# A change to a kernel

A Trainium2 kernel in raw Bass for eight cores. Each change is traced through the code before it is run; then its result is given, and at the end why.

## The inputs

From the reference program:

~~~python
kernel_name = 'mk_adaln_d1_jaxref_1024_23f766'
def setup_inputs(seed: int = 0):
    np.random.seed(seed)
    _w = jnp.asarray
    def _L0_attn_setup():
        import jax, jax.numpy as jnp
        import numpy as np
        DIM = 1024
        B, T = (4, 8192)
        key = jax.random.key(seed)
        ks = jax.random.split(key, 5)
        scale = 1.0 / np.sqrt(DIM)
        x = jax.random.normal(ks[0], (B, T, DIM), dtype=jnp.float32)
        w_in = jax.random.uniform(ks[1], (DIM, DIM), jnp.float32, -scale, scale)
        b_in = jax.random.uniform(ks[2], (DIM,), jnp.float32, -scale, scale)
        a = jnp.zeros((DIM,), jnp.float32)
        b = jnp.ones((DIM,), jnp.float32)
        w_out = jax.random.uniform(ks[3], (DIM, DIM), jnp.float32, -scale, scale)
        b_out = jax.random.uniform(ks[4], (DIM,), jnp.float32, -scale, scale)
        return {'x': x, 'w_in': w_in, 'b_in': b_in, 'a': a, 'b': b, 'w_out': w_out, 'b_out': b_out}
    _L0_attn_in = _L0_attn_setup()
    def _L0_ffn_setup():
        import jax, jax.numpy as jnp
        import numpy as np
        D_MODEL = 1024
        key = jax.random.key(seed)
        k_x, k_w, k_a1, k_a2 = jax.random.split(key, 4)
        x = jax.random.normal(k_x, (4, 2048, D_MODEL), dtype=jnp.float32)
        weight = jax.random.normal(k_w, (D_MODEL, D_MODEL), dtype=jnp.float32) * 0.02
        aux_weight1 = jax.random.normal(k_a1, (D_MODEL, D_MODEL), dtype=jnp.float32) * 0.02
        aux_weight2 = jax.random.normal(k_a2, (D_MODEL, D_MODEL), dtype=jnp.float32) * 0.02
        bias = jnp.zeros((D_MODEL,), dtype=jnp.float32)
        return {'x': x, 'weight': weight, 'aux_weight1': aux_weight1, 'aux_weight2': aux_weight2, 'bias': bias}
    _L0_ffn_in = _L0_ffn_setup()
    _L0_c = _w((lambda *s: np.random.randn(*s).astype(np.float32) * 0.05)(16, 1024))
    _L0_wmod = _w((lambda *s: np.random.randn(*s).astype(np.float32) * 0.05)(1024, 6 * 1024) * (1024 ** -0.5))
    _d = {
        "L0_attn_x": _L0_attn_in["x"],
        "L0_attn_w_in": _L0_attn_in["w_in"],
        "L0_attn_b_in": _L0_attn_in["b_in"],
        "L0_attn_a": _L0_attn_in["a"],
        "L0_attn_b": _L0_attn_in["b"],
        "L0_attn_w_out": _L0_attn_in["w_out"],
        "L0_attn_b_out": _L0_attn_in["b_out"],
        "L0_ffn_weight": _L0_ffn_in["weight"],
        "L0_ffn_aux_weight1": _L0_ffn_in["aux_weight1"],
        "L0_ffn_aux_weight2": _L0_ffn_in["aux_weight2"],
        "L0_ffn_bias": _L0_ffn_in["bias"],
        "L0_c": _L0_c,
        "L0_wmod": _L0_wmod,
    }
    _x0 = _d["L0_attn_x"]
    _d["L0_attn_x"] = jax.random.normal(jax.random.fold_in(jax.random.key(seed), 1), (16, 4096, 1024), dtype=_x0.dtype)
    del _x0
    return _d
~~~

## The kernel

This version passes the check below. Parts that the changes do not touch are left out, as marked.

~~~python
import contextlib
import numpy as np
import concourse.bass as bass
import concourse.mybir as mybir
from concourse.bass_utils import run_bass_kernel_spmd
F32 = mybir.dt.float32
BF16 = mybir.dt.bfloat16
AF = mybir.ActivationFunctionType
ALU = mybir.AluOpType
# ... lines 10 to 20 stand in the diff
O_SLOT = [0, 1, 2, 1, 0, 1, 2, 1]
W_AFTER = {3: 0, 4: 4, 5: 5, 6: 6, 7: 7, 8: 8, 9: 12}
O_AFTER = {3: 2, 4: 3, 5: 6, 6: 7, 7: 10}
W_QUAD = [0, 2, 3, 1, 0]
O_QUAD = [0, 2, 1, 3]
C_QUAD = [0, 2, 3, 1]
PREP_O = [0, 5, 6, 2, 1, 3, 4]
PREP_Q = [0, 3, 2, 3, 3, 0, 2]
# ... lines 29 to 38 stand in the diff
    return 2 * k + 3 if t == 3 and k + 2 < NCH else None
MOD_AFTER = {4: 0, 5: 1, 6: 2, 7: 3, 8: 4, 9: 5, 10: 6, 12: 7, 13: 8, 14: 9, 15: 10}
# ... lines 41 to 47 stand in the diff
    return 12 * n + 4 * i + m + 1
EV22, EV12, EV11 = 0, 1, 2
CP1, CP2, CP5 = 0, 1, 2
def build_program():
    nc = bass.Bass("TRN2", target_bir_lowering=False)
    x_h = nc.dram_tensor("x", [NCH, 4, 128, 4, 512], F32, kind="ExternalInput").ap()
    xt_h = nc.dram_tensor("xt", [NCH, 2, 128, 4, 1024], F32, kind="ExternalInput").ap()
# ... lines 55 to 63 left out
    out_h = nc.dram_tensor("out", [NCH, 4, 128, 4, 512], F32, kind="ExternalOutput").ap()
    ws_d = nc.dram_tensor("ws_d", [3, 7, 128, 2, 4, 512], BF16).ap()
    mr_d = nc.dram_tensor("mr_d", [2, 4, 512], F32).ap()
    with contextlib.ExitStack() as stp:
        def sb(name, shape, dt=F32):
            return stp.enter_context(nc.sbuf_tensor(name, shape, dt))
        def sem(name):
            return stp.enter_context(nc.semaphore(name))
        XA = sb("XA", [128, 4, 4, 512])
        YB = sb("YB", [128, 4, 4, 512])
        XC = sb("XC", [128, 4, 4, 512])
# ... lines 75 to 77 left out
        XR = sb("XR", [128, 4, 512])
        SQ = sb("SQ", [128, 2, 4, 512])
# ... lines 80 to 87 left out
        MOD = sb("MOD", [128, 48, 2])
# ... lines 89 to 95 left out
        Z = [stp.enter_context(nc.psum_tensor(f"z{i}", [128, 512], F32)) for i in range(4)]
        W = [stp.enter_context(nc.psum_tensor(f"w{i}", [128, 512], F32)) for i in range(4)]
        OST = [SS[:].rearrange("p a b c -> p (a b) c").bitcast(BF16),
               SQ[:, 0].bitcast(BF16)]
        WU = [XR[:, 0:2, :].rearrange("p a (b c) -> p (a b) c", c=128),
              XR[:, 2:4, :].rearrange("p a (b c) -> p (a b) c", c=128)]
# ... lines 102 to 128 left out
        s_ev = sem("s_ev")
        s_c21 = sem("s_c21")
        s_scan = sem("s_scan")
        s_tanh = sem("s_tanh")
        s_acc = [sem(f"s_acc{i}") for i in range(3)]
# ... lines 134 to 139 stand in the diff
        s_tk = sem("s_tk")
        s_sq = sem("s_sq")
        s_su = sem("s_su")
        s_stat = sem("s_stat")
        s_row = sem("s_row")
        s_b3 = sem("s_b3")
        s_b4 = sem("s_b4")
        s_vr = sem("s_vr")
        s_sd = sem("s_sd")
        s_rs = sem("s_rs")
# ... lines 150 to 164 stand in the diff
            return NCH - 1 if l == LN_LAST else (l - 2) // 2
        def xt_buf(K, h):
            return 1 if K < 2 else h
# ... lines 168 to 174 stand in the diff
                return 0 if k == 0 else 2 * k - 1
            return LN_LAST if k == NCH - 1 else 2 * k + 2
        def res_scale(n, i, m):
            t, k = SEQ[n]
# ... lines 179 to 182 left out
            if t == 2:
                return MOD[:, 16 + ct, b:b + 1], GAB[:, ct, b:b + 1]
            return 1.0, vecs[:, 4, ct:ct + 1]
        def md_bank(g):
            if g < 11:
                p = [q for q in MOD_AFTER if MOD_AFTER[q] == g][0]
                return Z[2:4] if p % 4 in (2, 3) else W[2:4]
            return Z[2:4] if g in MOD_GAP else W[2:4]
        def x2_ready(eng, k, i):
            if i == 3:
                eng.wait_ge(s_add, k + 1)
            else:
                eng.wait_ge(s_acc[i], 16 * (k + 1))
        def sync_program(sy):
            def raw_load(j):
                if j >= 3:
                    sy.wait_ge(s_wlo, j - 2)
                src = (a1_h if j < 5 else wt_h)[W_QUAD[j % 5]]
                sy.dma_start(out=SV[:, j % 3], in_=src).then_inc(s_rw[j % 3], 16)
            def prep_out(w, e):
                z = 7 * w + e
                sy.wait_ge(s_plo, z + 1)
                sy.dma_start(out=ws_d[w, PREP_O[e]].rearrange("p h k c -> p (h k c)"),
                             in_=OST[z % 2].rearrange("p a c -> p (a c)")
                             ).then_inc(s_po[z % 2], 16)
            def weight_load(q):
                if q >= 7 * NG:
                    return
                n, o = q // 7, q % 7
                g = SEQ[n][0] - 1
                if q < 3:
                    sy.wait_ge(s_mm, 4 * (13 + q) + 4)
                else:
                    sy.wait_ge(s_mm, mm_cnt((q - 3) // 7, (q - 3) % 7, 3))
                if o == 0 and SEQ[n][1] == 0:
                    zl = 7 * g + 6
# ... lines 219 to 224 stand in the diff
                else:
                    sy.wait_ge(s_add, k)
                sy.dma_start(out=XR[:], in_=x_h[k, RES_Q[3]]).then_inc(s_xr, 16)
            def xt_load(K, b, h):
                L = 4 * K + 2 * b + h
                if K < 2:
                    if L:
                        sy.wait_ge(s_tk, 4 * L)
                else:
                    sy.wait_ge(s_tk, 4 * (L - 1))
                    sy.wait_ge(s_su, 4 * (K - 1))
                    sy.wait_ge(s_po[1], 16 * 10)
                u = xt_buf(K, h)
                sy.dma_start(out=SQ[:, u].rearrange("p a c -> p (a c)"),
                             in_=xt_h[K, b, :, 2 * h:2 * h + 2].rearrange("p i c -> p (i c)")
                             ).then_inc(s_xt[u], 16)
# ... lines 241 to 247 stand in the diff
            raw_load(0)
            sy.dma_start(out=YB[:, 0], in_=a2_h[0]).then_inc(s_yq[0], 16)
            raw_load(1)
            sy.dma_start(out=YB[:, 2], in_=a2_h[2]).then_inc(s_yq[2], 16)
            raw_load(2)
            sy.dma_start(out=YB[:, 1], in_=a2_h[1]).then_inc(s_yq[1], 16)
            sy.dma_start(out=YB[:, 3], in_=a2_h[3]).then_inc(s_yq[3], 16)
            raw_load(3)
            for q in (0, 3, 2, 1):
                sy.dma_start(out=XA[:, q], in_=win_h[q]).then_inc(s_xq[q], 16)
            raw_load(4)
            xt_load(0, 0, 0)
            for i, q in ((0, 0), (1, 2), (2, 1)):
                sy.wait_ge(s_olo, i + 1)
                sy.dma_start(out=YB[:, q], in_=wout_h[q]).then_inc(s_yq[q], 16)
# ... lines 263 to 268 left out
            sy.wait_ge(s_olo, 4)
            sy.dma_start(out=YB[:, 3], in_=wout_h[3]).then_inc(s_yq[3], 16)
# ... lines 271 to 276 left out
            sy.wait_ge(s_plo, 7)
            for q in RES_Q:
                sy.dma_start(out=XA[:, q], in_=x_h[0, q]).then_inc(s_xq[q], 16)
# ... lines 280 to 287 left out
            for n, (t, k) in enumerate(SEQ):
                pt = SEQ[n - 1][0] if n else 0
                for o in range(7):
                    weight_load(7 * n + o + 3)
                    if n == 0 and o < 4:
                        prep_out(2, 2 * o)
# ... lines 294 to 302 stand in the diff
                        if o in (3, 4):
                            xt_load(k + 1, 0, o - 3)
                    if t == 3 and ln_ahead(n) is not None:
                        if o in (2, 3):
                            xt_load(k + 2, 1, o - 2)
                    if t == 1 and o == 5 and k + 1 < NCH:
                        sy.wait_ge(s_lo, 7 * n + 7)
                        for q in RES_Q:
                            sy.dma_start(out=XA[:, q], in_=x_h[k + 1, q]).then_inc(s_xq[q], 16)
                    if t == 2:
                        if o == 2:
# ... lines 314 to 326 stand in the diff
                    gp.wait_ge(s_md, u // 2)
                gp.dma_start(out=WU[u % 2], in_=wmod_h[u]).then_inc(s_mu[u % 2], 16)
            def spread(l):
                gp.wait_ge(s_rs, l + 1)
                if of_x(l):
                    gp.dma_start(out=mr_d[l % 2].rearrange("j (p i) -> p j i", i=4),
                                 in_=NT[:]).then_inc(s_b3, 16)
                else:
                    gp.dma_start(out=mr_d[l % 2].rearrange("j (g c) -> g j c", c=128),
                                 in_=SS[0:128:32, 0, 0, :].rearrange("p (j c) -> p j c", c=128)
                                 ).then_inc(s_b3, 16)
                gp.wait_ge(s_b3, 16 * (l + 1))
                if l == 0:
                    gp.wait_ge(s_po[0], 16 * 7)
                elif of_x(l):
                    gp.wait_ge(s_ap, 4 * l)
                gp.dma_start(out=SS[:].rearrange("p a b c -> p (a b) c"),
                             in_=mr_d[l % 2].partition_broadcast(128)).then_inc(s_b4, 16)
            def add_x(n, i):
                k = SEQ[n][1]
                if i == 2:
# ... lines 348 to 360 stand in the diff
            spread(0)
            for u in range(16, 48):
                mod_load(u)
            for n, (t, k) in enumerate(SEQ):
                if n == 1:
                    gp.wait_ge(s_po[0], 16 * 11)
                    spread(1)
                if ln_early(n) is not None and n > 1:
# ... lines 369 to 375 stand in the diff
                        add_out(n, 1)
                        spread(ln_ahead(n))
                        add_out(n, 2)
                        add_out(n, 3)
# ... lines 380 to 387 stand in the diff
                for kk in range(4):
                    te.matmul(ps[:], WR[:, wslot, 0, kk, c], OR[:, oslot, 0, kk, :],
                              start=(first and kk == 0), stop=False, skip_group_check=True)
                    te.matmul(ps[:], WR[:, wslot, 0, kk, c], OR[:, oslot, 1, kk, :],
                              start=False, stop=False, skip_group_check=True)
                for kk in range(4):
                    mm = te.matmul(ps[:], WR[:, wslot, 1, kk, c], OR[:, oslot, 0, kk, :],
# ... lines 395 to 415 left out
            def stats(l, ps):
                te.wait_ge(s_su, 4 * chunk_of(l) + 4)
                for j in range(4):
                    c = slice(128 * j, 128 * j + 128)
                    for g in range(4):
                        mm = te.matmul(ps[32 * g:32 * g + 32, c], ones[:],
                                       SS[:, j // 2, j % 2, 128 * g:128 * g + 128],
                                       start=True, stop=True)
                mm.then_inc(s_stat, 1)
# ... lines 425 to 427 left out
            for p in range(16):
                te.wait_ge(s_wlo, SW[p] + 1)
                te.wait_ge(s_olo, SO[p] + 1)
                bank = Z if p % 4 < 2 else W
# ... lines 432 to 444 left out
            for n, (t, k) in enumerate(SEQ):
                le = ln_early(n)
                for o in range(7):
# ... lines 448 to 450 left out
                    for m in range(4):
# ... lines 452 to 460 left out
                        elif o == 1:
                            te.wait_ge(s_cp, ev_cnt(n, CP1, m))
                        elif o == 2:
                            if n == 0:
                                te.wait_ge(s_gev, 28 + m + 1)
                            else:
                                te.wait_ge(s_ev, ev_cnt(n - 1, EV11, m))
                            if m == 2 and n < 2:
                                te.wait_ge(s_mde, (14, 24)[n])
                            if m == 3 and n < 2:
# ... lines 471 to 478 stand in the diff
                            te.wait_ge(s_cp, ev_cnt(n, CP5, m))
                        elif o == 5:
                            te.wait_ge(s_ev, ev_cnt(n, EV22, m))
                        else:
                            te.wait_ge(s_ev, ev_cnt(n, EV12, m))
                        block((W if o in (2, 4, 6) else Z)[m], q % 3, q % 3, m, o in (0, 2, 6))
# ... lines 485 to 488 left out
                        if n == 1 and (o, m) in MOD_G2:
                            te.wait_ge(s_ev, ev_cnt(0, EV11, 3))
# ... lines 491 to 493 left out
                        if o == 2 and m == 1 and le is not None and n > 1:
                            te.wait_ge(s_ev, ev_cnt(n - 1, EV11, 3))
                            stats(le, W[3])
                if n == 0:
# ... lines 498 to 506 stand in the diff
                inst.then_inc(s_dv, 1)
                own[0] += 1
# ... lines 509 to 514 left out
            def o_lo(i):
                src = (YB if i < 4 else XC)[:, O_QUAD[i % 4]]
# ... lines 517 to 519 left out
            def prep_lo(w, e):
                z = 7 * w + e
                R = (XA, YB, YB)[w]
                ve.wait_ge(s_phi, z + 1)
                if e == 1:
                    ve.scalar_tensor_tensor(prep_dst(z, 1),
                                            R[:, PREP_Q[e]], -1.0, prep_dst(z, 0),
                                            ALU.mult, ALU.subtract).then_inc(s_plo, 1)
# ... lines 528 to 530 left out
            def prep_s(w, i):
                R = (XA, YB, YB)[w]
                if i == 0:
# ... lines 534 to 537 left out
                    ve.tensor_tensor(R[:, 3], R[:, 1], R[:, 3], ALU.add).then_inc(s_pc, 1)
                elif i == 1:
                    ve.tensor_tensor(R[:, 3], R[:, 3], R[:, 0], ALU.subtract).then_inc(s_pc, 1)
                elif i == 2:
# ... lines 542 to 550 left out
            def traw(n, i):
                X = src_of(n)
                t, k = SEQ[n]
# ... lines 554 to 557 left out
                if i == 0:
                    if n:
                        ve.wait_ge(s_ev, ev_cnt(n - 1, EV22, 3))
                    ve.tensor_tensor(SV[:, 2], X[:, 1], X[:, 0], ALU.subtract).then_inc(s_t, 1)
                elif i == 1:
                    ve.wait_ge(s_lo, 7 * n + 1)
                    ve.wait_ge(s_t, 4 * n + 1)
                    ve.tensor_tensor(X[:, 0], X[:, 3], SV[:, 2], ALU.subtract).then_inc(s_t, 1)
                elif i == 2:
                    ve.tensor_tensor(X[:, 1], X[:, 3], X[:, 1], ALU.subtract).then_inc(s_t, 1)
                else:
                    ve.tensor_tensor(X[:, 0], X[:, 0], X[:, 2], ALU.subtract).then_inc(s_t, 1)
            def evict(n, e):
                t, k = SEQ[n]
                i = (0, 1, 3)[e]
                ps = (Z, W, W)[e]
# ... lines 574 to 589 stand in the diff
                k = SEQ[n][1]
                q = RES_Q[i]
                if i == 2:
                    ve.wait_ge(s_c21, 4 * n + 4)
                else:
                    ve.wait_ge(s_ev, ev_cnt(n, (EV22, EV12, None, EV11)[i], 3))
# ... lines 596 to 599 left out
                for m in range(4):
                    ct = 4 * (q // 2) + m
                    last = ve.tensor_tensor_scan(
                        YB[:, q, m], avs[:, ct:ct + 1].broadcast_to([128, 512]),
                        YB[:, q, m], CAR[:, q, m], ALU.mult, ALU.add)
                mark(last)
                settle()
                ve.tensor_copy(CAR[:, q], YB[:, q, :, 511:512]).then_inc(s_scan, 1)
            def add(n):
# ... lines 609 to 616 stand in the diff
                q = RES_Q[i]
                b = q % 2
                sq = SQ[:, i % 2]
                x2_ready(ve, j, i)
                if j or i:
                    ve.wait_ge(s_su, 4 * j + i)
                ve.tensor_tensor(TT[:], X[:, q, 0:2], X[:, q, 2:4], ALU.add)
                ve.wait_ge(s_sq, 4 * j + i + 1)
                mark(ve.tensor_tensor(sq[:, 0:2], sq[:, 0:2], sq[:, 2:4], ALU.add))
                settle()
                if i % 2 == 0:
                    ve.tensor_tensor(SS[:, 0, b], TT[:, 0], TT[:, 1], ALU.add)
                    ve.tensor_tensor(SS[:, 1, b], sq[:, 0], sq[:, 1], ALU.add).then_inc(s_su, 1)
                else:
                    ve.tensor_tensor(TT[:, 0], TT[:, 0], TT[:, 1], ALU.add)
                    mark(ve.tensor_tensor(sq[:, 0], sq[:, 0], sq[:, 1], ALU.add))
                    settle()
                    ve.tensor_tensor(SS[:, 0, b], SS[:, 0, b], TT[:, 0], ALU.add)
                    ve.tensor_tensor(SS[:, 1, b], SS[:, 1, b], sq[:, 0], ALU.add).then_inc(s_su, 1)
            def moments(l):
                if of_x(l):
                    return NT[:, 0:2], NT[:, 2:4], VR[:]
                return SS[:, 0, 0, 0:256], SS[:, 0, 0, 256:512], SS[:, 0, 1, 0:256]
            def variance(l):
                M, E, V = moments(l)
                if of_x(l):
                    ve.wait_ge(s_tk, 16 * chunk_of(l) + 16)
                else:
                    ve.wait_ge(s_row, chunk_of(l) + 1)
                mark(ve.tensor_tensor(V, M, M, ALU.mult))
                settle()
                ve.scalar_tensor_tensor(V, E, 1e-5, V, ALU.add, ALU.subtract).then_inc(s_vr, 1)
            def rstd(l):
                M, E, V = moments(l)
                ve.wait_ge(s_sd, l + 1)
                ve.reciprocal(E, V).then_inc(s_rs, 1)
            def apply(l, i):
                X = ln_src(l)
                q = APPLY_Q[i]
                b = q % 2
                if i == 0:
# ... lines 658 to 666 stand in the diff
                settle()
                ve.tensor_tensor(X[:, q], X[:, q],
                                 SS[:, 1, b].unsqueeze(1).broadcast_to([128, 4, 512]),
                                 ALU.mult).then_inc(s_ap, 1)
            def plus_one(v):
                ve.tensor_scalar_add(MOD[:, 8 * v:8 * v + 8, :], MOD[:, 8 * v:8 * v + 8, :],
                                     1.0).then_inc(s_modv, 1)
            def clamp(v):
                g = MOD[:, 8 * v:8 * v + 8, :]
                mark(ve.tensor_single_scalar(MSK[:], g, 0.0, ALU.is_ge))
                settle()
                mark(ve.tensor_scalar(SGN[:], MSK[:], 2.0, -1.0, ALU.mult, ALU.add))
                settle()
                mark(ve.tensor_tensor(MSK[:], g, SGN[:], ALU.mult))
# ... lines 681 to 683 left out
                ve.tensor_tensor(g, MSK[:], SGN[:], ALU.mult).then_inc(s_modv, 1)
# ... lines 685 to 692 left out
            ve.tensor_tensor(bb[:], vecs[:, 1], vecs[:, 2], ALU.mult)
# ... lines 694 to 726 left out
            variance(0)
            rstd(0)
            o_lo(7)
            w_lo(9)
            apply(0, 0)
            ve.wait_ge(s_mde, 8)
            plus_one(1)
            for i in range(1, 4):
                apply(0, i)
# ... lines 736 to 739 left out
            for n, (t, k) in enumerate(SEQ):
                pt = SEQ[n - 1][0] if n else 0
                late_in = n - 1 in LATE
                late = n in LATE
                nx = not late and n + 1 < NG
                le = ln_early(n)
                ll = LN_LAST if k == NCH - 1 else 2 * k + 2
                lp = ln_ahead(n - 1) if n else None
                la = ln_ahead(n)
                if n and not late_in:
                    evict(n - 1, EV11)
                if pt == 2 and not late_in:
                    add(n - 1)
                    lo(n, 2)
                    sums(le, 1)
                    traw(n, 2)
                    sums(le, 2)
                    sums(le, 3)
# ... lines 758 to 760 left out
                if n == 1:
                    variance(le)
                    rstd(le)
# ... lines 764 to 778 left out
                if lp is not None:
                    apply(lp, 0)
                lo(n, 4)
                if lp is not None:
                    apply(lp, 1)
                    apply(lp, 2)
                if le is not None and n > 1:
                    variance(le)
                    rstd(le)
# ... lines 788 to 794 left out
                if lp is not None:
                    apply(lp, 3)
                if n == 1:
                    apply(le, 0)
                    apply(le, 1)
                if n == 0:
                    prep_lo(2, 6)
                evict(n, EV22)
                lo(n, 6)
                if n == 1:
                    apply(le, 2)
                elif le is not None:
                    apply(le, 0)
                    apply(le, 1)
                evict(n, EV12)
                if nx:
                    if n == 1 or le is None:
                        traw(n + 1, 0)
                        lo(n + 1, 0)
                    else:
                        apply(le, 2)
                        lo(n + 1, 0)
                        traw(n + 1, 0)
# ... lines 818 to 823 stand in the diff
                    ve.wait_ge(s_modv, 2)
                    ve.tensor_tensor(GAB[:], MOD[:, 16:24, :],
                                     vecs[:, 3].unsqueeze(2).broadcast_to([128, 8, 2]),
                                     ALU.mult).then_inc(s_modv, 1)
# ... lines 828 to 833 left out
                if t == 2:
                    sums(ll, 0)
# ... lines 836 to 842 stand in the diff
                    scan(n, 3)
                if n == 1:
# ... lines 845 to 866 stand in the diff
                if i in W_AFTER:
                    sc.wait_ge(s_mm, 4 * W_AFTER[i] + 4)
                sc.activation(WR[:, W_SLOT[i], 0], SV[:, i % 3], AF.Identity).then_inc(s_whi, 1)
            def o_hi(i):
# ... lines 871 to 876 left out
                src = (YB if i < 4 else XC)[:, O_QUAD[i % 4]]
                sc.activation(OR[:, O_SLOT[i], 0], src, AF.Identity).then_inc(s_ohi, 1)
            def g_evict(g, i):
                p = 8 * g + 2 * i + 1
                dst = (XC, YB)[g]
                if g == 1 and i == 0:
                    sc.wait_ge(s_plo, 14)
                bank = Z if i % 2 == 0 else W
                for m in range(4):
                    sc.wait_ge(s_mm, 4 * p + m + 1)
                    sc.activation(dst[:, C_QUAD[i], m], bank[m][:],
                                  AF.Identity).then_inc(s_gev, 1)
            def md_evict(g):
                pc, pr = md_bank(min(g, 23))
                if g >= 1:
                    sc.wait_ge(s_mds, g)
                    sc.activation(MOD[:, 2 * g - 2:2 * g, :],
                                  pc[:, 0:4].rearrange("p (a b) -> p a b", b=2),
                                  AF.Identity).then_inc(s_mde, 1)
                if g < 24:
                    sc.wait_ge(s_md, g + 1)
                    sc.activation(MRW[:], pr[:, 0:256].rearrange("p (a b) -> p a b", b=128),
                                  AF.Identity).then_inc(s_mdr, 1)
            def prep_hi(w, e):
                z = 7 * w + e
                R = (XA, YB, YB)[w]
# ... lines 903 to 914 left out
                sc.activation(prep_dst(z, 0), R[:, q], AF.Identity,
                              scale=(-1.0 if e == 1 else 1.0)).then_inc(s_phi, 1)
            def hi(n, o):
                q = 7 * n + o
                t, k = SEQ[n]
# ... lines 920 to 930 left out
                sc.activation(OR[:, q % 3, 0], t_src(n, o), AF.Identity).then_inc(s_hi, 1)
            def copies(n, c, m0=0, m1=4):
                i = (3, 1, 0)[c]
                bank = (Z, Z, W)[c]
                for m in range(m0, m1):
                    sc.wait_ge(s_mm, mm_cnt(n, c, m))
                    if c == CP1 and n:
                        sc.wait_ge(s_ev, ev_cnt(n - 1, EV11, m))
                    scale, bias = res_scale(n, i, m)
                    sc.activation(SV[:, c, m], bank[m][:], AF.Identity, scale=scale,
                                  bias=bias).then_inc(s_cp, 1)
            def c21(n):
# ... lines 943 to 964 stand in the diff
                if k == 0 and i == 0:
                    sc.wait_ge(s_modv, 5)
                if i == 2:
# ... lines 968 to 977 stand in the diff
                u = xt_buf(K, h)
                L = 4 * K + 2 * b + h
# ... lines 980 to 983 left out
                v = SQ[:, u].rearrange("p (i a) c -> p i (a c)", i=2)
                for i in range(2):
                    sc.activation(v[:, i], v[:, i], AF.Identity, scale=1.0 / D,
                                  accum_out=NT[:, b, 2 * h + i:2 * h + i + 1]).then_inc(s_tk, 1)
                for i in range(2):
                    sc.wait_ge(s_tk, 4 * L + i + 1)
                    sc.activation(v[:, i], v[:, i], AF.Square, scale=32.0,
                                  accum_out=NT[:, 2 + b, 2 * h + i:2 * h + i + 1]
                                  ).then_inc(s_tk, 1)
            def square(l, i):
                j = chunk_of(l)
                q = RES_Q[i]
                if j == 0 and i < 2:
                    sc.wait_ge(s_po[1], 16 * 10)
# ... lines 998 to 1004 stand in the diff
            def sqrt(l):
                sc.wait_ge(s_vr, l + 1)
                V = VR[:] if of_x(l) else SS[:, 0, 1, 0:256]
                sc.activation(V, V, AF.Sqrt).then_inc(s_sd, 1)
            def affine(l, i):
                X = ln_src(l)
                q = APPLY_Q[i]
                if i == 0 and l == 0:
                    sc.wait_ge(s_modv, 1)
                if i == 0 and l == 2:
                    sc.wait_ge(s_modv, 5)
                sc.wait_ge(s_ap, 4 * l + i + 1)
                v = aff_idx(l)
                for m in range(4):
                    ct = 4 * (q // 2) + m
                    b = q % 2
                    sc.activation(X[:, q, m], X[:, q, m], AF.Identity,
                                  scale=MOD[:, v + 8 + ct, b:b + 1],
                                  bias=MOD[:, v + ct, b:b + 1]).then_inc(s_af, 1)
# ... lines 1024 to 1071 left out
            sqrt(0)
# ... lines 1073 to 1079 left out
            affine(0, 0)
            affine(0, 1)
            md_evict(9)
            affine(0, 2)
            affine(0, 3)
# ... lines 1085 to 1088 left out
            for n, (t, k) in enumerate(SEQ):
                pt = SEQ[n - 1][0] if n else 0
                late_in = n - 1 in LATE
                late = n in LATE
                nx = not late and n + 1 < NG
                le = ln_early(n)
                ll = LN_LAST if k == NCH - 1 else 2 * k + 2
# ... lines 1096 to 1102 left out
                copies(n, CP1, 0, 2)
# ... lines 1104 to 1108 left out
                if pt == 2 and not late_in:
                    square(le, 1)
                if pt == 3:
                    tanh(n - 1, EV11)
                copies(n, CP1, 2, 4)
                if pt == 2 and not late_in:
                    square(le, 2)
                if pt == 3:
                    scale(n - 1, 2)
                if n == 0:
                    md_evict(12)
                if n == 1:
                    md_evict(23)
                    sqrt(1)
                if n == 0:
                    hi(n, 3)
                    prep_hi(2, 2)
                    copies(n, CP2, 0, 2)
                    md_evict(13)
                    prep_hi(2, 3)
                    copies(n, CP2, 2, 4)
                    md_evict(14)
                elif n == 1:
                    copies(n, CP2, 0, 2)
                    md_evict(24)
# ... lines 1134 to 1141 stand in the diff
                    if la is not None:
                        tokens(k + 2, 0, 0)
                    copies(n, CP2)
                    if pt == 3:
                        scale(n - 1, 3)
# ... lines 1147 to 1150 left out
                if lp is not None:
                    copies(n, CP5, 0, 1)
                    affine(lp, 0)
                    copies(n, CP5, 1, 4)
                    affine(lp, 1)
                elif n > 1 and le is not None:
                    copies(n, CP5, 0, 1)
                    row(le, W[3])
                    sqrt(le)
                    copies(n, CP5, 1, 4)
                else:
                    if la is not None:
                        tokens(k + 2, 0, 1)
                    copies(n, CP5)
# ... lines 1165 to 1167 left out
                if lp is not None:
                    affine(lp, 2)
                    affine(lp, 3)
                if n == 1:
                    affine(le, 0)
                if n == 0:
                    tokens(1, 0, 0)
                if la is not None:
                    tokens(k + 2, 1, 0)
                hi(n, 6)
                if n == 1:
                    affine(le, 1)
                elif le is not None:
                    affine(le, 0)
                if t == 3:
                    tanh(n, EV22)
                if n == 0:
                    tokens(1, 0, 1)
                if la is not None:
# ... lines 1187 to 1189 left out
                if n == 1:
                    affine(le, 2)
                elif le is not None:
                    affine(le, 1)
                    affine(le, 2)
                if t == 3:
                    scale(n, 0)
                    tanh(n, EV12)
# ... lines 1198 to 1200 left out
                if n == 1:
                    affine(le, 3)
                elif le is not None:
                    affine(le, 3)
                if n == 0:
                    tokens(1, 1, 0)
                if la is not None:
                    sqrt(la)
                if t == 3:
                    scale(n, 1)
                if t == 2:
                    square(ll, 0)
                if n == 0:
# ... lines 1214 to 1233 stand in the diff
        F3 = {}
        for n_, (t_, k_) in enumerate(SEQ):
            if t_ == 3:
                F3[n_] = len(F3)
        with nc.Block() as blk:
            @blk.sync
            def _(sy):
                sync_program(sy)
            @blk.gpsimd
            def _(gp):
                pool_program(gp)
# ... lines 1245 to 1257 left out
def kernel(**inputs):
# ... lines 1259 to 1276 left out
    for core in range(8):
        xt = x[2 * core:2 * core + 2].reshape(2, NCH, 128, 4, D)
        xc = x[2 * core:2 * core + 2].reshape(2, NCH, 512, 2, 4, 128)
        ct = cmat[2 * core:2 * core + 2].reshape(2, 8, 128)
        in_maps.append(dict(
            common,
            x=np.ascontiguousarray(xc.transpose(1, 3, 0, 5, 4, 2).reshape(NCH, 4, 128, 4, 512)),
# ... lines 1284 to 1287 left out
    out = np.stack([np.asarray(r["out"]).reshape(NCH, 2, 2, 128, 4, 512) for r in res.results])
    out = out.transpose(0, 3, 1, 6, 2, 5, 4)
    return np.ascontiguousarray(out.reshape(16, 4096, D)).astype(np.float32)
~~~

## The check

Each version is built for the chip and then run in the instruction-level simulator with its race detector on. The run must end, and the outputs must be finite and agree with the reference within bounds. A version can fail by a data race, a semaphore race, a deadlock, NaN or inf, wrong values, a read of memory that it has not written, or a refusal by the build. The simulator fills memory that was never written with NaN and refuses most reads of bytes that still belong to an earlier tile.

## Change 1, to the kernel above

~~~diff
--- before.py
+++ after.py
@@ -10,11 +10,11 @@
 D = 1024
 NCH = 8
 SEQ = [(1, 0), (2, 0)]
-for _k in range(1, NCH):
+for _k in range(1, NCH - 1):
     SEQ += [(1, _k), (3, _k - 1), (2, _k)]
-SEQ += [(3, NCH - 1)]
+SEQ += [(1, NCH - 1), (2, NCH - 1), (3, NCH - 2), (3, NCH - 1)]
 NG = len(SEQ)
-LATE = (0, NG - 2)
+LATE = (0, NG - 4)
 SW = [0, 1, 2, 3, 3, 2, 1, 4, 5, 6, 7, 8, 8, 7, 6, 9]
 SO = [0, 1, 1, 0, 2, 3, 3, 2, 4, 5, 5, 4, 6, 7, 7, 6]
 W_SLOT = [0, 1, 2, 0, 0, 2, 1, 0, 2, 2]
@@ -29,10 +29,11 @@
 RES_Q = [3, 1, 2, 0]
 APPLY_Q = [0, 1, 3, 2]
 G3_PLACE = [1, 3, 0, 2]
+LN_LAST = 2 * NCH - 1
 def ln_early(n):
-    t, k = SEQ[n]
-    if t == 1 and k >= 1:
-        return 2 * k
+    if n > 1 and SEQ[n - 1][0] == 2:
+        k = SEQ[n - 1][1]
+        return LN_LAST if k == NCH - 1 else 2 * k + 2
     return 1 if n == 1 else None
 def ln_ahead(n):
     t, k = SEQ[n]
@@ -41,7 +42,6 @@
 MOD_G1 = {(0, 1): 11, (0, 3): 12, (1, 1): 13, (1, 3): 14}
 MOD_GAP = range(15, 22)
 MOD_G2 = {(0, 1): 22, (0, 3): 23}
-LN_LAST = 2 * NCH - 1
 def mm_cnt(n, o, m):
     return 64 + 4 * (7 * n + o) + m + 1
 def ev_cnt(n, i, m):
@@ -134,6 +134,7 @@
         s_add = sem("s_add")
         s_xr = sem("s_xr")
         s_scl = sem("s_scl")
+        s_fin = sem("s_fin")
         s_oac = [sem(f"s_oac{i}") for i in range(4)]
         s_sto = [sem(f"s_sto{i}") for i in range(4)]
         s_xt = [sem("s_xt0"), sem("s_xt1")]
@@ -150,15 +151,18 @@
         s_ap = sem("s_ap")
         s_dv = sem("s_dv")
         s_af = sem("s_af")
+        def x2_of(k):
+            return XA if k == NCH - 1 else XC
         def src_of(n):
-            return {1: XA, 2: YB, 3: XC}[SEQ[n][0]]
+            t, k = SEQ[n]
+            return x2_of(k) if t == 3 else (XA, YB)[t - 1]
         def t_src(n, o):
             X = src_of(n)
             return [X[:, 0], X[:, 0], SV[:, 2], X[:, 1], X[:, 3], X[:, 0], X[:, 2]][o]
         def ln_src(l):
-            return XA if (l == 0 or (l % 2 == 1 and l != LN_LAST)) else XC
+            return XA if of_x(l) else x2_of(chunk_of(l))
         def of_x(l):
-            return ln_src(l) is XA
+            return l == 0 or (l % 2 == 1 and l != LN_LAST)
         def chunk_of(l):
             if of_x(l):
                 return (l + 1) // 2
@@ -168,7 +172,7 @@
         def xt_cnt(K, b, h):
             return 2 * b + h + 1 + 4 * K if K < 2 else 2 * (K - 2) + b + 1 + (8 if h else 0)
         def aff_idx(l):
-            return 0 if ln_src(l) is XA else 24
+            return 0 if of_x(l) else 24
         def src_ln(n):
             t, k = SEQ[n]
             if t == 1:
@@ -219,6 +223,14 @@
                     sy.wait_ge(s_po[0], 16 * (zl // 2 + 1))
                     sy.wait_ge(s_po[1], 16 * ((zl + 1) // 2))
                 sy.dma_start(out=WR[:, q % 3], in_=ws_d[g, o]).then_inc(s_wl[q % 3], 16)
+            def xr_last():
+                sy.wait_ge(s_add, NCH)
+                sy.wait_ge(s_sto[RES_Q[3]], 16 * NCH)
+                sy.dma_start(out=XR[:], in_=out_h[NCH - 1, RES_Q[3]]).then_inc(s_xr, 16)
+            def store_last(m):
+                sy.wait_ge(s_fin, m + 1)
+                sy.dma_start(out=out_h[NCH - 1, RES_Q[3], :, m], in_=XA[:, G3_PLACE[3], m]
+                             ).then_inc(s_oac[G3_PLACE[3]], 16)
             def xr_load(k):
                 if k == 0:
                     sy.wait_ge(s_md, 24)
@@ -241,7 +253,7 @@
             def store(k, i):
                 x2_ready(sy, k, i)
                 q = RES_Q[i]
-                sy.dma_start(out=out_h[k, q], in_=XC[:, q]).then_inc(s_sto[q], 16)
+                sy.dma_start(out=out_h[k, q], in_=x2_of(k)[:, q]).then_inc(s_sto[q], 16)
             sy.dma_start(out=vecs[:], in_=vec_h).then_inc(s_vec, 16)
             sy.dma_start(out=silc[:], in_=c_h).then_inc(s_vec, 16)
             sy.dma_start(out=sel[:], in_=sel_h).then_inc(s_vec, 16)
@@ -294,9 +306,10 @@
                         if o < 3:
                             prep_out(2, 2 * o + 1)
                     if o == 0 and pt == 2 and n - 1 not in LATE:
-                        store(k - 1, 1)
-                        store(k - 1, 3)
-                        store(k - 1, 2)
+                        kp = SEQ[n - 1][1]
+                        store(kp, 1)
+                        store(kp, 3)
+                        store(kp, 2)
                     if n == 0 and o in (0, 2, 4, 6):
                         xt_load(1, o // 4, o % 4 // 2)
                     if t == 1 and k >= 1 and k + 1 < NCH:
@@ -314,13 +327,13 @@
                             xr_load(k)
                         if o == 6:
                             store(k, 0)
-                if t == 2 and n in LATE:
-                    store(k, 1)
-                    store(k, 2)
-                    store(k, 3)
+                    if n == NG - 1 and o == 3:
+                        xr_last()
+            for m in range(4):
+                store_last(m)
             for q in range(4):
                 sy.wait_ge(s_sto[q], 16 * NCH)
-                sy.wait_ge(s_oac[q], 16 * NCH)
+                sy.wait_ge(s_oac[q], 16 * (NCH + (3 if q == G3_PLACE[3] else 0)))
         def pool_program(gp):
             def mod_load(u):
                 if u >= 2:
@@ -348,13 +361,13 @@
                     gp.wait_ge(s_c21, 4 * n + 4)
                 else:
                     gp.wait_ge(s_ev, ev_cnt(n, (EV22, EV12)[i], 3))
-                gp.dma_start(out=XC[:, RES_Q[i]], in_=x_h[k, RES_Q[i]],
+                gp.dma_start(out=x2_of(k)[:, RES_Q[i]], in_=x_h[k, RES_Q[i]],
                              accum_op=ALU.add).then_inc(s_acc[i], 16)
             def add_out(n, i):
                 k = SEQ[n][1]
                 gp.wait_ge(s_scl, 4 * k + i + 1)
                 gp.wait_ge(s_sto[RES_Q[i]], 16 * (k + 1))
-                gp.dma_start(out=out_h[k, RES_Q[i]], in_=XC[:, G3_PLACE[i]],
+                gp.dma_start(out=out_h[k, RES_Q[i]], in_=src_of(n)[:, G3_PLACE[i]],
                              accum_op=ALU.add).then_inc(s_oac[G3_PLACE[i]], 16)
             for u in range(16):
                 mod_load(u)
@@ -369,7 +382,7 @@
                     spread(ln_early(n))
                 if t == 3:
                     if ln_ahead(n) is None:
-                        for i in range(4):
+                        for i in range(3 if n == NG - 1 else 4):
                             add_out(n, i)
                     else:
                         add_out(n, 0)
@@ -380,8 +393,6 @@
                 if t == 2:
                     for i in range(3):
                         add_x(n, i)
-                    if k == NCH - 1:
-                        spread(LN_LAST)
         def tensor_program(te):
             def block(ps, wslot, oslot, m, first):
                 c = slice(m * 128, m * 128 + 128)
@@ -471,8 +482,6 @@
                                 te.wait_ge(s_mdr, (15, 24)[n])
                             if m == 3 and le is not None and n > 1:
                                 te.wait_ge(s_row, chunk_of(le) + 1)
-                            if m == 3 and n == NG - 1:
-                                te.wait_ge(s_row, NCH)
                         elif o == 3:
                             te.wait_ge(s_cp, ev_cnt(n, CP2, m))
                         elif o == 4:
@@ -498,9 +507,6 @@
                     te.wait_ge(s_c21, 4)
                     for g in MOD_GAP:
                         mod_step(g)
-                if t == 2 and n in LATE:
-                    te.wait_ge(s_ev, ev_cnt(n, EV11, 3))
-                    stats(LN_LAST, W[3])
         def vector_program(ve):
             own = [0]
             def mark(inst):
@@ -574,16 +580,16 @@
                 sv = SV[:, (2, 1, 0)[e]]
                 o = (3, 4, 6)[e]
                 q = RES_Q[i]
-                if t == 2 and k >= 1:
+                if t == 2 and 1 <= k < NCH - 1:
                     ve.wait_ge(s_oac[q], 16 * k)
                 for m in range(4):
                     ve.wait_ge(s_mm, mm_cnt(n, o, m))
                     ve.wait_ge(s_cp, ev_cnt(n, (CP5, CP2, CP1)[e], m))
                     if t == 3:
-                        ve.tensor_tensor(XC[:, G3_PLACE[i], m], ps[m][:], sv[:, m],
+                        ve.tensor_tensor(src_of(n)[:, G3_PLACE[i], m], ps[m][:], sv[:, m],
                                          ALU.add).then_inc(s_ev, 1)
                     else:
-                        dst = YB if t == 1 else XC
+                        dst = YB if t == 1 else x2_of(k)
                         ve.scalar_tensor_tensor(dst[:, q, m], ps[m][:], res_scale(n, i, m)[0],
                                                 sv[:, m], ALU.mult, ALU.add).then_inc(s_ev, 1)
             def scan(n, i):
@@ -609,8 +615,16 @@
                 k = SEQ[n][1]
                 ve.wait_ge(s_xr, 16 * (k + 1))
                 ve.wait_ge(s_ev, ev_cnt(n, EV11, 3))
-                ve.tensor_tensor(XC[:, RES_Q[3]], XC[:, RES_Q[3]], XR[:],
+                X = x2_of(k)
+                ve.tensor_tensor(X[:, RES_Q[3]], X[:, RES_Q[3]], XR[:],
                                  ALU.add).then_inc(s_add, 1)
+            def fin_last():
+                ve.wait_ge(s_xr, 16 * (NCH + 1))
+                pl = G3_PLACE[3]
+                for m in range(4):
+                    ve.wait_ge(s_tanh, 3 * NCH - 1 + m + 1)
+                    ve.scalar_tensor_tensor(XA[:, pl, m], XA[:, pl, m], MOD[:, 40 + m, 0:1],
+                                            XR[:, m], ALU.mult, ALU.add).then_inc(s_fin, 1)
             def sums(l, i):
                 X = ln_src(l)
                 j = chunk_of(l)
@@ -658,9 +672,8 @@
                     ve.wait_ge(s_b4, 16 * (l + 1))
                 if of_x(l):
                     ve.wait_ge(s_xq[q], 16 * (chunk_of(l) + 2))
-                if X is XC:
-                    k = NCH - 1 if l == LN_LAST else (l - 2) // 2
-                    ve.wait_ge(s_sto[q], 16 * (k + 1))
+                if not of_x(l):
+                    ve.wait_ge(s_sto[q], 16 * (chunk_of(l) + 1))
                 mark(ve.tensor_tensor(X[:, q], X[:, q],
                                       SS[:, 0, b].unsqueeze(1).broadcast_to([128, 4, 512]),
                                       ALU.subtract))
@@ -818,6 +831,9 @@
                         apply(le, 3)
                 if n == 1:
                     apply(le, 3)
+                elif late and le is not None:
+                    apply(le, 2)
+                    apply(le, 3)
                 if n == 0:
                     ve.wait_ge(s_mde, 12)
                     clamp(2)
@@ -836,7 +852,7 @@
                 if la is not None:
                     variance(la)
                     rstd(la)
-                if n == 0:
+                if late:
                     scan(n, 1)
                     scan(n, 2)
                     evict(n, EV11)
@@ -845,22 +861,13 @@
                     ve.wait_ge(s_mde, 24)
                     plus_one(4)
                     clamp(5)
-                if late and t == 2:
-                    evict(n, EV11)
-                    add(n)
-                    sums(LN_LAST, 1)
-                    sums(LN_LAST, 2)
-                    sums(LN_LAST, 3)
-                    variance(LN_LAST)
-                    rstd(LN_LAST)
-                    for i in range(4):
-                        apply(LN_LAST, i)
                 if late:
                     lo(n + 1, 0)
                     traw(n + 1, 0)
                     traw(n + 1, 1)
                     lo(n + 1, 1)
             evict(NG - 1, EV11)
+            fin_last()
         def scalar_program(sc):
             def w_hi(i):
                 sc.wait_ge(s_rw[i % 3], 16 * (i // 3 + 1))
@@ -943,22 +950,28 @@
                 t, k = SEQ[n]
                 if n == 0:
                     sc.wait_ge(s_plo, 21)
-                if t == 2 and k >= 1:
+                if t == 2 and 1 <= k < NCH - 1:
                     sc.wait_ge(s_oac[2], 16 * k)
                 for m in range(4):
                     sc.wait_ge(s_mm, mm_cnt(n, 5, m))
                     scale, bias = res_scale(n, 2, m)
                     if t == 3:
-                        a = sc.activation(XC[:, G3_PLACE[2], m], Z[m][:], AF.Tanh,
+                        a = sc.activation(src_of(n)[:, G3_PLACE[2], m], Z[m][:], AF.Tanh,
                                           scale=1.0, bias=bias)
                     else:
-                        a = sc.activation((YB if t == 1 else XC)[:, 2, m], Z[m][:], AF.Identity,
+                        a = sc.activation((YB if t == 1 else x2_of(k))[:, 2, m], Z[m][:], AF.Identity,
                                           scale=scale, bias=bias)
                     a.then_inc(s_c21, 1)
             def tanh(n, e):
                 pl = G3_PLACE[(0, 1, 3)[e]]
                 sc.wait_ge(s_ev, ev_cnt(n, e, 3))
-                sc.activation(XC[:, pl], XC[:, pl], AF.Tanh).then_inc(s_tanh, 1)
+                X = src_of(n)
+                sc.activation(X[:, pl], X[:, pl], AF.Tanh).then_inc(s_tanh, 1)
+            def tanh_last():
+                pl = G3_PLACE[3]
+                for m in range(4):
+                    sc.wait_ge(s_ev, ev_cnt(NG - 1, EV11, m))
+                    sc.activation(XA[:, pl, m], XA[:, pl, m], AF.Tanh).then_inc(s_tanh, 1)
             def scale(n, i):
                 k = SEQ[n][1]
                 pl = G3_PLACE[i]
@@ -968,10 +981,11 @@
                     sc.wait_ge(s_c21, 4 * n + 4)
                 else:
                     sc.wait_ge(s_tanh, 3 * k + (1, 2, None, 3)[i])
+                X = src_of(n)
                 for m in range(4):
                     ct = [4 + m, m, 4 + m, m][i]
                     b = [1, 1, 0, 0][i]
-                    f = sc.activation(XC[:, pl, m], XC[:, pl, m], AF.Identity,
+                    f = sc.activation(X[:, pl, m], X[:, pl, m], AF.Identity,
                                       scale=MOD[:, 40 + ct, b:b + 1])
                 f.then_inc(s_scl, 1)
             def tokens(K, b, h):
@@ -998,7 +1012,7 @@
                 x2_ready(sc, j, i)
                 if 4 * j + i >= 2:
                     sc.wait_ge(s_su, 4 * j + i - 1)
-                sc.activation(SQ[:, i % 2], XC[:, q], AF.Square).then_inc(s_sq, 1)
+                sc.activation(SQ[:, i % 2], x2_of(j)[:, q], AF.Square).then_inc(s_sq, 1)
             def row(l, ps):
                 sc.wait_ge(s_stat, chunk_of(l) + 1)
                 sc.activation(SS[:, 0, 0, :], ps[:], AF.Identity).then_inc(s_row, 1)
@@ -1134,8 +1148,9 @@
                     copies(n, CP2, 2, 4)
                     hi(n, 3)
                 elif le is not None:
-                    copies(n, CP2)
+                    copies(n, CP2, 0, 1)
                     square(le, 3)
+                    copies(n, CP2, 1, 4)
                     hi(n, 3)
                 else:
                     hi(n, 3)
@@ -1214,20 +1229,11 @@
                     for g in MOD_GAP:
                         md_evict(g)
                     tokens(1, 1, 1)
-                if late and t == 2:
-                    square(LN_LAST, 1)
-                    square(LN_LAST, 2)
-                    square(LN_LAST, 3)
-                    row(LN_LAST, W[3])
-                    sqrt(LN_LAST)
-                    for i in range(4):
-                        affine(LN_LAST, i)
                 if late:
                     hi(n + 1, 0)
                     hi(n + 1, 1)
-            tanh(NG - 1, EV11)
             scale(NG - 1, 2)
-            scale(NG - 1, 3)
+            tanh_last()
         def prep_dst(z, h):
             v = OST[z % 2].rearrange("p a c -> p (a c)")
             return v[:, 2048 * h:2048 * h + 2048].rearrange("p (k c) -> p k c", c=512)
~~~

### Trace

1. Diff hunk by hunk.
- `SEQ`/`LATE`: chunk 7 becomes n=20 (1,7), 21 (2,7), 22 (3,6), 23 (3,7); NG=24, LATE=(0,20).
- `ln_early`: now follows any type-2 step.
- `x2_of`, `src_of`, `ln_src`, `of_x`, `aff_idx`: chunk 7's x2 moves from XC to XA.
- Sync: `xr_last`, `store_last`, `kp`, the `x2_of` store, and a final `s_oac[2]` count of 16*11.
- Pool: `x2_of`/`src_of` operands, three add_outs at the end, trailing `spread` gone.
- Tensor: the special stats and `s_row` wait go.
- Vector: evict targets, `fin_last`, apply waits, late branches.
- Scalar: c21/tanh/scale targets, `tanh_last`, a split `copies(n, CP2)`, late block trimmed.

2. LN order. `ln_early(2)` gives 2, n=5 gives 4, n=20 gives 14 (previous is (2,6)), n=22 gives 15, n=21 and n=23 give None. `ln_ahead` gives 13 at n=18 and None at 22. So LNs run 0,1,2,...,13 (n=18/19),14 (n=20),15 (n=22), each once. Counts such as `16 * (l + 1)` on s_b4, `l + 1` on s_rs and `4 * l + i + 1` on s_ap stay monotone. `chunk_of(15)` is 7, so stats waits s_su 32 and row 8.

3. Does writing x2 of chunk 7 into XA destroy something live? XA holds x of chunk 7, loaded at n=17, normalised by LN 13 and consumed by n=20. The evicts of n=21 wait `mm_cnt(n, o, m)`. Those matmuls follow n=20's matmuls on TensorE, where the Trainium skill says MATMULs complete in program order, and n=20's matmuls need its hi and lo casts. `lo` and `traw` are on Vector itself, `traw` ahead of the last lo cast that n=20's matmuls need, so that chain covers both. No later x load exists, since `k + 1 < NCH` fails at n=20. Dropping the `s_oac` wait at k=7 is right: no add_out has read XA before then.

4. XC keeps chunk 6 through n=21. LN 14 applies in n=20. With `nx` False, the branch holding `apply(le, 2)` is skipped, but `elif late and le is not None` supplies applies 2 and 3. The scalar affines 1, 2, 3 depend on `le`, not on `nx`. At n=22 src_of is XC and `src_ln` is 14. Nothing writes XC between.

5. Late step n=20. Vector: applies, then scans 1 and 2, `evict(n, EV11)`, scan 3, then `lo(21,0)`, traw 0, traw 1, `lo(21,1)`. Scalar: affines, then `hi(21,0)`, `hi(21,1)`. This is the pattern of n=0. At n=21 `late_in` suppresses a second `evict(20, EV11)`. The lines that call scan 0 and the non-late scans of n-1 are left out; whether their guard is `late_in` or n>1 cannot be read, so no finding rests on them.

6. Step n=22 is the first type 3 with `le` set. Could it deadlock? Vector: evict(21,EV11), add(21), lo(22,2), sums(15,1), traw(22,2), sums 2 and 3. Scalar: square 1 between CP1 copies, square 2 after them, CP2 copy 0, square 3, then CP2 copies 1 to 3 and hi(22,3). Square 3 waits s_add 8, from add(21), which needs XR. That load was issued at n=21 o=2 after s_add 7. Sums 3 needs square 3, which needs no later Vector work than sums 1 (`4*j+i-1` = 30). The chain closes.

7. PSUM at n=22. At o=2 m=1, stats waits `s_ev` of (21,EV11,3) before writing W[3]; row reads it after s_stat 8, and block m=3 waits `s_row` 8. Scalar takes CP5 copy 0, then row, then copies 1 to 3, and stats precedes block m=3 on TensorE. The bank is ordered both ways. The removed `n == NG - 1` wait guarded only the removed late stats.

8. Pool at n=22: spread(15) waits s_rs 16, given by rstd(15) in n=22, before add_out(22,*). Chunk 7's add_x came at n=21, so sums do not wait on Pool behind spread. mr_d[1] was last read by LN 13, whose s_b4 preceded apply(13), ahead of rstd(15). No cycle.

9. Stores of chunk 7: `store(7,0)` at n=21 o=6, the others at n=22 o=0 with kp=7. The preceding `weight_load(157)` waits block (22,0), which needs no Vector or Scalar work later than n=21. For chunk 6, kp=6 at n=20.

10. Step n=22 to 23: apply(15,0) and (15,1), evict EV12, apply 2, lo(23,0), traw(23,0), apply 3. Affine 0 precedes any read of X[:,0] through src_ln 15, as for an ordinary (1,k) to (3,k-1) pair. tanh(22,EV22), scale(22,0) and tanh(22,EV12) interleave with the affines. They touch XC, while the affines touch XA. affine(15,2) needs apply 2 after evict(22,EV12), whose matmuls need only casts issued earlier on Scalar.

11. s_tanh: chunks 0 to 6 give 21, (23,EV22) and (23,EV12) make 23, and tanh_last adds 24 to 27. `fin_last` waits `3 * NCH - 1 + m + 1` = 24+m. Match. s_scl reaches 4*7+3; the missing 32 has no waiter, since add_out uses range(3).

12. Residual. `xr_last` waits s_add 8 (XR's old reader finished) and `s_sto[0]` 128 (out_h[7,0] landed), then reloads XR; s_xr becomes 144 = 16*9, as fin_last waits. The value is x2 quadrant 0, and the tanh piece lies in XA[:,2]. For i=3, scale used ct=m, b=0, hence `MOD[:, 40 + m, 0:1]`, correct. The Vector operands are [128,512] SBUF tensors with a [128,1] scalar, all starting at partition 0, so legal.

13. Is the final DRAM rewrite ordered? store_last(m) waits s_fin m+1, which follows the whole xr_last read. No accumulating DMA aims at out_h[7,0], since add_out(23,3) is gone. So the read-then-write of out_h is closed.

14. `s_oac[2]` now takes increments from Pool and Sync. Chunks 0 to 6 give 112, store_last gives 64, total 176 = 16*(8+3). Intermediate waits go only to 96 (k=6), met well before store_last can be issued; the final wait demands every increment. An early pass is therefore impossible. The Trainium skill does not say that a semaphore fed from two issuing queues is refused.

15. Weighing: no printed line fails. The riskiest new access is `store_last` rewriting out_h[7,0] after XR has read it, closed by `sy.wait_ge(s_fin, m + 1)` behind fin_last's `s_xr` wait. The residual risks are the left-out scan guards at n=21, which could give wrong values, and the mixed increments of `s_oac[2]`. The forecast is a pass.

Verdict before the run: it passes the check (chance of passing: 83 in 100).

### Result

The version failed with a semaphore race.

~~~text
SemaphoreRace: SP (I-701) increments semaphore 152:s_oac2 from 112 to 128 and is not ordered after Pool (I-16783)'s wait for it >= 112, which can be met by Pool (I-1016) (incremented it to 112) and also by this update: on hardware the wait may pass after either.
~~~

## Trying a fix

The message says that SP (I-701) raises s_oac2 from 112 to 128 with nothing ordering this after Pool's wait (I-16783) for 112, which Pool (I-1016) had met. Seven `add_out(n, 3)` DMAs, chunks 0 to 6, give 16*7 = 112, so I-701 is `store_last(0)`. No printed Pool line waits on s_oac; the wait is likely one of Pool for its own DMAs at the end. `store_last` waits only s_fin, which orders it neither after that wait nor after Pool's increments. The line that sets it off is `).then_inc(s_oac[G3_PLACE[3]], 16)`. The repair must keep SP's increments off Pool's count. A semaphore of their own does so without depending on the unprinted wait. s_oac[2] then ends at 112, the new one at 64. No other printed semaphore gained a second issuer.

~~~diff
--- before.py
+++ after.py
@@ -136,4 +136,5 @@
         s_scl = sem("s_scl")
         s_fin = sem("s_fin")
+        s_lst = sem("s_lst")
         s_oac = [sem(f"s_oac{i}") for i in range(4)]
         s_sto = [sem(f"s_sto{i}") for i in range(4)]
@@ -231,5 +232,5 @@
                 sy.wait_ge(s_fin, m + 1)
                 sy.dma_start(out=out_h[NCH - 1, RES_Q[3], :, m], in_=XA[:, G3_PLACE[3], m]
-                             ).then_inc(s_oac[G3_PLACE[3]], 16)
+                             ).then_inc(s_lst, 16)
             def xr_load(k):
                 if k == 0:
@@ -334,5 +335,6 @@
             for q in range(4):
                 sy.wait_ge(s_sto[q], 16 * NCH)
-                sy.wait_ge(s_oac[q], 16 * (NCH + (3 if q == G3_PLACE[3] else 0)))
+                sy.wait_ge(s_oac[q], 16 * (NCH - (1 if q == G3_PLACE[3] else 0)))
+            sy.wait_ge(s_lst, 64)
         def pool_program(gp):
             def mod_load(u):
~~~

Only Pool now raises s_oac[2], and SP's last wait asks for exactly the 112 that seven chunks supply. The four `store_last` DMAs raise s_lst to 64, and its only printed wait takes the full total, so no partial count can pass it. One more semaphore should fit in 256. The remaining risk is a second fault hidden behind this one, in the late steps, or a left-out wait for 128 on s_oac[2]. Neither is indicated by a printed line, so a pass is expected. Chance of passing: 86 in 100.

The patched version passed the check.

The run confirms that taking SP's increments off s_oac[2] clears the report; the patched version was not run on a chip. It cures the fault and gives up nothing. "nor after Pool's increments" is too wide: `c21` at (2, 6) waits for 96, so only chunk 6's is unordered. Calling the wait Pool's closing one is a guess: `pool_program` stands in full above and has no wait on s_oac, so the wait comes from left-out lines or from what the library adds.

## Why change 1 failed

The rule is settled from the tools' source: an increment that a `>=` wait did not count, but that could meet it in place of one it did, must be ordered after that wait, or after the increments it counted. The DMA page of the Trainium skill gives the related rule of one semaphore per in-flight slot. Before the change Pool was the sole issuer. Chip harm is unclear: Pool's wait may pass early, but SP still waited for 176, all eleven DMAs.

The trace in hindsight. Step 14 went wrong. It saw both issuers and recounted 112 + 64 = 176 correctly, then concluded "An early pass is therefore impossible". That holds for SP's final wait and the `16 * k` waits up to 96, and was assumed for every waiter. Its premise "Intermediate waits go only to 96" is also false: the message shows a Pool wait for 112. Its last sentence asked whether two issuing queues are refused. The question was order: with two DMAs in flight on one semaphore, a threshold can be filled by the other's completions. The printed code showed the missing order: `sy.wait_ge(s_fin, m + 1)` never traces back to `add_out(22, 3)`, so 96 + 16 by SP reads the same as 112 by Pool. Step 15 listed the mixed increments as a residual risk yet forecast a pass; its "no printed line fails" is false too. Steps 12 and 13, on the reload of XR and the rewrite of `out_h[7,0]`, hold; the patched version left both as they were.

To carry over. When a change adds an increment, such as a second queue's DMA, to a semaphore on which waits already count, check that the new increment is ordered after every earlier threshold's wait, closing waits included, or after the increments which that wait counted; a correct final total does not show that.
